# A change to a kernel

A Trainium2 kernel in raw Bass. Each change is traced through the code before it is run; then its result is given, and at the end why.

## The inputs

The reference program's inputs, by name, type and shape:

~~~text
x: float32 [3125, 128]
src: int32 [100000]
dst: int32 [100000]
L0_gnn_Wl0: float32 [128, 256]
L0_gnn_bl0: float32 [256]
L0_gnn_Wr0: float32 [128, 256]
L0_gnn_Wl1: float32 [256, 128]
L0_gnn_bl1: float32 [128]
L0_gnn_Wr1: float32 [256, 128]
L0_gnn_scale0: float32 []
L0_gnn_scale1: float32 []
L1_gnn_in_W: float32 [128, 128]
L1_gnn_in_b: float32 [128]
L1_gnn_dn_W: float32 [3, 128, 128]
L1_gnn_dn_b: float32 [3, 128]
L1_gnn_dn_g: float32 [3, 128]
L1_gnn_dn_beta: float32 [3, 128]
L1_gnn_pool_w: float32 [3, 128]
L1_gnn_bot_W: float32 [128, 128]
L1_gnn_bot_b: float32 [128]
L1_gnn_up_W: float32 [3, 256, 128]
L1_gnn_up_b: float32 [3, 128]
L1_gnn_up_g: float32 [3, 128]
L1_gnn_up_beta: float32 [3, 128]
L1_gnn_out_W: float32 [128, 128]
L1_gnn_out_b: float32 [128]
~~~

## The kernel

This version passes the check below. Parts that the changes do not touch are left out, as marked.

~~~python
from contextlib import ExitStack
import concourse.bass as bass
from concourse import mybir
ALU = mybir.AluOpType
ACT = mybir.ActivationFunctionType
AX = mybir.AxisListType
F32 = mybir.dt.float32
F16 = mybir.dt.float16
BF16 = mybir.dt.bfloat16
FP8 = mybir.dt.float8e4
I32 = mybir.dt.int32
U32 = mybir.dt.uint32
P = 128
NODES, FEAT, EDGES = 3125, 128, 100000
TILES = -(-NODES // P)
TAIL = NODES - (TILES - 1) * P
PAD = TILES * P
BLOCKS = 7
BLOCK = 448
COLS = BLOCKS * BLOCK
assert NODES <= COLS <= PAD
WIN = 8
WINDOWS = COLS // WIN
# ... lines 24 to 27 left out
GROUPS = 4
KEYS = TILES * WIN
CHUNK_DESTS = ((0, 6), (0, WIN), (5, WIN))
HOT_DESTS = ((0, 6), (2, WIN), (5, WIN))
LATE_WINDOWS = (NODES - 1) // WIN
BATCH = 8
# ... lines 34 to 40 stand in the diff
MOST = 15 * COUNT
BLOCK_BATCHES = BLOCK // (BATCH * WIN)
FIRST_SUMS = 4
# ... lines 44 to 50 stand in the diff
GEN_STEPS = EC + TILES
LASTS = EC // GRAIN
PACK = 4096
SUMS = [("agg", 0), ("agg", 1), ("agg", 2), ("deg", 0), ("agg", 3), ("agg", 4), ("deg", 1), ("agg", 5), ("deg", 2),
        ("agg", 6), ("deg", 3)] + [("agg", u) for u in range(7, 12)]
# ... lines 56 to 61 left out
FIRST_UNIT = 3
V_IN_B, V_DN_B, V_DN_G, V_DN_BETA, V_POOL, V_BOT_B, V_UP_B, V_UP_G, V_UP_BETA, V_OUT_B = 0, 1, 4, 7, 10, 13, 14, 17, 20, 23
# ... lines 64 to 67 left out
LEVEL_TILES = tuple(-(-n // P) for n in LAYOUT_NODES)
PITCH = (PAD,) + tuple(n + P for n in LAYOUT_NODES[1:])
SKIP_BLOCKS = (tuple((b * BLOCK, BLOCK) for b in range(BLOCKS)), ((0, 391), (391, 391), (782, 390), (1172, 390))) + (((0, 391), (391, 390)),) * 2
# ... lines 71 to 76 left out
TURN_BANKS = 3
NODE_MIDDLE = 1562.0
ROW = (PAD, 13 * P, 7 * P, 4 * P)
# ... lines 80 to 82 left out
def fours(tiles):
    return [(t, min(4, tiles - t)) for t in range(0, tiles, 4)]
def threes(tiles):
    return [(t, min(3, tiles - t)) for t in range(0, tiles, 3)]
# ... lines 87 to 110 left out
UNIT_SCALE = 8192.0
RSQRT_MAGIC = 1597463007.0
RSQRT_SCALE = 3.0 / 8.0
GROUPS4 = [(t, min(4, TILES - t)) for t in range(0, TILES, 4)]
# ... lines 115 to 127 left out
def gnn_kernel(nc, a, out):
    with ExitStack() as ctx:
# ... lines 130 to 148 left out
        parts, region3 = region34[:, 0:6400], region34[:, 6400:12800]
        ident = sb("ident", [P, P], F32)
# ... lines 151 to 156 left out
        nodebuf = sb("nodebuf", [P, PAD], F32)
# ... lines 158 to 179 left out
        tiny = sb("tiny", [P, 12, TILES], F32)
# ... lines 181 to 208 left out
        def tiles(ap):
            return ap.rearrange("p (t f) -> p t f", t=TILES)
# ... lines 211 to 215 left out
        h0t, agg0t = region2[:, 0:PAD], region2[:, PAD:2 * PAD]
        parts0 = parts[:, 0:3200].bitcast(F16).rearrange("p (t k f) -> p t k f", t=TILES, k=2)
# ... lines 218 to 295 left out
        psum = ctx.enter_context(nc.psum_tensor("psum", [P, 8, 512], F32))
# ... lines 297 to 304 left out
        gathered = [sem(f"gathered{g}") for g in range(GROUPS)]
# ... lines 306 to 310 left out
        pair_done = sem("pair_done")
        bank_free = sem("bank_free")
# ... lines 313 to 327 left out
        h0_ready = sem("h0_ready")
        h0_squared = sem("h0_squared")
        scaled0 = sem("scaled0")
        hi0_ready = sem("hi0_ready")
        parts0_ready = sem("parts0_ready")
        h0_turned = sem("h0_turned")
        h0t_ready = sem("h0t_ready")
# ... lines 335 to 421 left out
        gen_ids_ready = sem("gen_ids_ready")
        gen_hot_ready = sem("gen_hot_ready")
        skip_out = gen_used = sem("skip_out_or_gen_used")
        gen_summed = sem("gen_summed")
# ... lines 426 to 431 stand in the diff
        BOUND_TURN, FIT_TURN = 4, 12
        AGG_PASSES = ((0, 4), (4, 6), (6, BLOCKS))
        LN_PARTS = ((0, 14), (14, 20), (20, TILES))
        PROJECT_BANKS = (0, 1, 2, 3, 0, 1, 2, 3, 4, 5, 0, 1, 2)
# ... lines 436 to 459 left out
        X_ENDS = [tuple(sum(COL_BLOCKS[0][b1 - 1]) for _, b1 in PASSES[0]) if c[0] == "in" else () if c[0] == "out"
# ... lines 461 to 467 left out
        SKIP_PASSES = ((0, 0, 3, 0), (0, 3, 4, 7), (0, 4, BLOCKS, 0), (1, 0, 3, 0), (1, 3, 4, 3))
# ... lines 469 to 489 left out
        def src_block(level, m):
            at, words = gathered_src[level]
            return region12[:, at + m * words:at + (m + 1) * words]
        def dst_block(level, n):
            at, words = gathered_dst[level]
            return region12[:, at + n * words:at + (n + 1) * words]
        def up_block(level, t):
            at, words = up_block_at[level][t], ROW[level] // 4
            return region12[:, at:at + words]
        def skip_sizes(p):
            level, b0, b1, bank = SKIP_PASSES[p]
# ... lines 501 to 504 left out
        def turn_unit(level, u):
            e, halves = u % 2, half_units(level)
            k = (before(ACT_TURNS, level) if e == 0 else before(DVE_TURNS, level)) + u // 2
            bank = TURN_BANKS * e + k % TURN_BANKS
            if u < len(halves):
                g, d0, count, at, n = halves[u]
# ... lines 511 to 528 left out
        def load_x(eng, signal):
# ... lines 530 to 532 left out
            eng.dma_start(nodebuf[0:TAIL, whole:PAD], a["x"][whole:NODES, :]).then_inc(signal, DMA)
        @block.sync
        def _(sp):
# ... lines 536 to 554 left out
            sp.wait_ge(h0t_ready, len(GROUPS4))
# ... lines 556 to 558 left out
            def store_tiles(t0, t1):
                sp.dma_start(out[t0 * P:t1 * P, :].rearrange("(t p) f -> p t f", p=P),
                             nodebuf[:, t0 * P:t1 * P].rearrange("p (t f) -> p t f", f=FEAT)).then_inc(stored, DMA)
            def store_tail():
                sp.dma_start(out[whole:NODES, :], nodebuf[0:TAIL, whole:PAD]).then_inc(stored, DMA)
            with sp.If(general < 1):
# ... lines 565 to 573 left out
                sp.dma_start(xs_dram[0], nodebuf[:]).then_inc(xs_out, DMA)
# ... lines 575 to 600 left out
                sp.dma_start(nodebuf[:], xs_dram[0]).then_inc(xs_in, DMA)
# ... lines 602 to 607 left out
                sp.wait_ge(final_ready, len(GROUPS4))
                store_tail()
                sp.wait_ge(stored, (len(full_groups) + 1) * DMA)
            with sp.Else():
                load_x(sp, x_again)
                loaded = 0
                for i, (kind, level, slot, slots, norm) in enumerate(CONVS):
# ... lines 615 to 618 left out
                    if kind == "up":
                        sp.wait_ge(xs_out, DMA * 3)
                        sp.wait_ge(hw_ready, len(GROUPS4) * i)
# ... lines 622 to 634 left out
                sp.wait_ge(final_ready, len(GROUPS4))
# ... lines 636 to 639 left out
        def _(pool):
# ... lines 641 to 643 left out
            pool.memset(ident[:], 0.0).then_inc(pool_step, 1)
# ... lines 645 to 670 left out
            pool.tensor_copy(ident_h[:], ident[:]).then_inc(more_consts, 1)
# ... lines 672 to 718 left out
            with pool.Else():
# ... lines 720 to 730 left out
                for n, (what, which) in enumerate(SUMS):
# ... lines 732 to 753 left out
                    def self_loops(t):
                        pool.tensor_scalar(gen_hot, gen_cols, gen_nodes[:, t:t + 1], COUNT, ALU.is_equal, ALU.mult).then_inc(gen_hot_ready, 1)
# ... lines 756 to 772 left out
        def _(dve):
            steps = [0]
            def step(ins):
                ins.then_inc(dve_step, 1)
                steps[0] += 1
                dve.wait_ge(dve_step, steps[0])
# ... lines 779 to 792 left out
            def inverse_norms(inv, norm, squares_sum):
                half = tiny[:, 11, :]
                step(nc.vector.tensor_scalar(norm, squares_sum, 1e-30, None, ALU.max))
                rsqrt(inv, norm, half)
                step(nc.vector.tensor_scalar(inv, inv, 1e12, None, ALU.min))
                step(nc.vector.tensor_tensor(norm, squares_sum, inv, ALU.mult))
            def layernorm(src, to, junk, n):
# ... lines 800 to 802 left out
                nc.vector.tensor_tensor(tiles(src), tiles(src), per_node(total), ALU.add).then_inc(centered, 1)
                dve.wait_ge(centered, n)
                dve.wait_ge(squared, n - 1)
                step(nc.vector.tensor_reduce(total, tiles(junk), AX.X, ALU.add))
                step(nc.vector.tensor_scalar(total, total, 1.0 / FEAT, 1e-5, ALU.mult, ALU.add))
                rsqrt(inv, total, tiny[:, 11, :])
                return nc.vector.scalar_tensor_tensor(tiles(to), tiles(src), 0.0, per_node(inv), ALU.max, ALU.mult)
# ... lines 810 to 818 left out
            def fit_weights(i):
                _, _, slot, slots, _ = CONVS[i]
                fitted[0] += 1
                nc.vector.tensor_scalar(diag_fit, ident[:], fit[:, i:i + 1], None, ALU.mult).then_inc(diag_ready, 1)
# ... lines 823 to 827 left out
            nc.vector.memset(nodebuf[:, PAD - P:PAD], 0.0).then_inc(pads_zeroed, 1)
# ... lines 829 to 837 left out
            nc.vector.tensor_scalar(row_i[:].rearrange("p (g o) -> p g o", o=1), psum[:, 4:4 + GROUPS, 32:33], float(ROWS - 1), None, ALU.min).then_inc(rows_known, 1)
            dve.wait_ge(x_in, 2 * DMA)
            for t in range(TILES):
                last = nc.vector.bn_stats(stats[:, t, :], tiles(nodebuf[:])[:, t, :])
            step(last)
            shift, inv, ss, norm0, unit, apart, spread = (tiny[:, k, :] for k in (0, 1, 2, 3, 4, 5, 6))
# ... lines 844 to 851 left out
            def edge_keys(g):
                dve.wait_ge(gathered[g], DMA)
                low, high, dest = work[2 * (g % 2)].bitcast(I32), work[2 * (g % 2) + 1].bitcast(I32), edge_rows[:, g, :]
                loc = key_rows[:, g, :]
                nc.vector.tensor_scalar(low, edge_rows[:, g, :], P - 1, None, ALU.bitwise_and)
                nc.vector.tensor_scalar(high, edge_rows[:, g, :], 7, PACK // P - 1, ALU.logical_shift_right, ALU.bitwise_and)
                step(nc.vector.tensor_scalar(dest, edge_rows[:, g, :], 12, None, ALU.logical_shift_right))
# ... lines 859 to 871 stand in the diff
            dve.wait_ge(by_edge_ready, 2 * GROUPS)
            for r in range(2):
                nc.vector.memset(hot_key[:, r, 1, :, 0:HOT_DESTS[1][0] * TILES, :], 0.0)
            for b in range(BATCHES):
# ... lines 876 to 881 stand in the diff
                lo_of = by_edge[:, 0, b].rearrange("p c (j i) -> p (c j) i", i=2)
                nc.vector.tensor_tensor(hot_lo[:, r].rearrange("p c j n i -> p (c j) n i"),
                                        iota_lo[:].rearrange("p (o n) i -> p o n i", o=1).broadcast_to((P, CHUNKS * BATCH_PAIRS, P, 2)),
                                        lo_of.rearrange("p q (o i) -> p q o i", o=1).broadcast_to((P, CHUNKS * BATCH_PAIRS, P, 2)),
                                        ALU.is_equal).then_inc(hot_ready, 1)
                for c in range(CHUNKS):
                    k0, k1 = hot_keys(late)[c]
                    key_of = by_edge[:, 1, b, c].rearrange("p (j o i) -> p j o i", o=1, i=2)
                    nc.vector.tensor_tensor(hot_key[:, r, c, :, k0:k1, :],
                                            iota_key[:, k0:k1, :].rearrange("p (o n) i -> p o n i", o=1).broadcast_to((P, BATCH_PAIRS, k1 - k0, 2)),
                                            key_of.broadcast_to((P, BATCH_PAIRS, k1 - k0, 2)),
                                            ALU.is_equal).then_inc(hot_ready, 1)
            def count_uncovered():
                late, outside = missed[:, 0, :], missed[:, 1, :]
                last_batch, last_at = divmod(LATE_WINDOWS, BATCH)
# ... lines 897 to 915 left out
            def degrees(level, by_edges):
# ... lines 917 to 920 left out
                step(nc.vector.tensor_scalar(deg, psum[:, 7, 0:TILES], 1.0 / COUNT, 1.0, ALU.mult, ALU.max))
# ... lines 922 to 929 left out
            def blocks_of(unit, b0, b1, take):
                for b in range(b0, b1):
                    if b in (0, 4):
                        dve.wait_ge(agg_half, 2 * unit + (1 if b == 0 else 2))
                    take(b).then_inc(blocks_out, 1)
            def first_agg(to):
                return lambda b: nc.vector.tensor_scalar(to[:, b * BLOCK:(b + 1) * BLOCK], psum[:, b, 0:BLOCK],
                                                         1.0 / (UNIT_SCALE * COUNT), None, ALU.mult)
# ... lines 938 to 983 left out
            for n, i in enumerate(fixed):
                nc.vector.tensor_scalar(diag_fits[:, n, :], ident[:], fit[:, i:i + 1], None, ALU.mult).then_inc(diag_ready, 1)
            step(nc.vector.tensor_reduce(search[:, 16:17], uncovered[:], AX.X, ALU.add))
            dve.wait_ge(excess_ready, CHECKS)
            nc.vector.tensor_reduce(search[:, 17:18], excess[:], AX.X, ALU.add).then_inc(flag_sums_in, 1)
# ... lines 989 to 1123 left out
            def first_layer():
# ... lines 1125 to 1130 left out
                dve.sem_inc(blocks_out, BLOCKS)
                dve.wait_ge(w2_ready, 8 * DMA)
                factor, other, total = (tiny[:, k, :] for k in (1, 6, 7))
                unit, length, scaled = (tiny[:, k, :] for k in (4, 5, 2))
# ... lines 1135 to 1139 left out
                def unit_factors(n):
# ... lines 1141 to 1149 left out
                    v.tensor_scalar(scaled[:, t0:t1], scaled[:, t0:t1], 1e12, UNIT_SCALE, ALU.min, ALU.mult).then_inc(rns_ready, 1)
# ... lines 1151 to 1180 left out
            def layers(by_edges):
# ... lines 1182 to 1188 left out
                if by_edges:
# ... lines 1190 to 1200 left out
                    nc.vector.tensor_scalar(tiny[:, 4, :], tiny[:, 4, :], UNIT_SCALE, None, ALU.mult).then_inc(rns_ready, 1)
# ... lines 1202 to 1238 left out
                dve.wait_ge(h2t_ready, len(GROUPS4))
# ... lines 1240 to 1303 left out
                for i, (kind, level, slot, slots, norm) in enumerate(CONVS):
                    unit, v = FIRST_UNIT + i, nc.vector
# ... lines 1306 to 1308 left out
                    if i in UNSCALED:
                        step(v.tensor_reduce(bounds[:, slot:slot + 1], nodes_t, AX.X, ALU.max, apply_absolute_value=True))
                        v.tensor_scalar(abs_w.bitcast(I32), weights[:].bitcast(I32), 0x7FFFFFFF, None, ALU.bitwise_and).then_inc(abs_ready, 1)
                        dve.wait_ge(bound_ready, 2 + UNSCALED.index(i))
                        fit_powers(i, i + 1, psum[:, 7, 16 + i:17 + i])
                        fit_weights(i)
                    for t in range(TILES if i in POOLED else 0):
                        dve.wait_ge(hi_ready, TILES * i + t + 1)
                        v.scalar_tensor_tensor(parts0[:, t, 1, :], agg_t[:, t * P:(t + 1) * P], dcol[:, level, 0, t:t + 1],
                                               parts0[:, t, 0, :], ALU.mult, ALU.subtract).then_inc(lo_ready, 1)
# ... lines 1319 to 1334 left out
                    dve.wait_ge(blocks_out, BLOCKS * (unit + 1))
                    real = agg_t[:, 0:NODES] if level == 0 else agg_t[:, 0:COLS]
                    kept = k_all
                    if norm is None:
                        bias = vec({"in": V_IN_B, "bot": V_BOT_B, "out": V_OUT_B}[kind])
# ... lines 1340 to 1347 left out
                    else:
                        g, beta, bias = ((V_DN_G, V_DN_BETA, V_DN_B) if kind == "dn" else (V_UP_G, V_UP_BETA, V_UP_B))
# ... lines 1350 to 1381 left out
            def unet(add_x, scale_rows):
# ... lines 1383 to 1394 left out
                def turn(level):
                    for u in range(1, turns(level), 2):
                        e, k, bank, to, source = turn_unit(level, u)
# ... lines 1398 to 1403 left out
                        v.tensor_copy(to, source, saturate=False).then_inc(dve_turned, 1)
                def pick(level):
# ... lines 1406 to 1409 left out
                    at = search_at[level]
# ... lines 1411 to 1451 left out
                    def look(source, start, n):
# ... lines 1453 to 1456 left out
                        v.tensor_reduce(search[:, 16:16 + FAN], compare, AX.X, ALU.add).then_inc(totals_in, 1)
# ... lines 1458 to 1587 left out
                for i, (kind, level, slot, slots, norm) in enumerate(CONVS):
# ... lines 1589 to 1596 left out
                    if i == 5:
                        step(v.tensor_reduce(bounds[:, slot:slot + 1], level_x[3][:, 0:LAYOUT_NODES[3]], AX.X, ALU.max, apply_absolute_value=True))
                        v.tensor_scalar(abs_up.bitcast(I32), weights[:, slot:slot + 2, :].bitcast(I32), 0x7FFFFFFF, None, ALU.bitwise_and).then_inc(abs_ready, 1)
                        dve.wait_ge(bound_ready, 2 + UNSCALED.index(i))
# ... lines 1601 to 1604 left out
                    for t in range(n_src):
                        bank = 4 + t // 4 % 4
# ... lines 1607 to 1674 left out
                    if norm is not None:
                        normed += 1
                        g, beta, bias = ((V_DN_G, V_DN_BETA, V_DN_B) if kind == "dn" else (V_UP_G, V_UP_BETA, V_UP_B))
# ... lines 1678 to 1680 left out
                        v.tensor_scalar(total, mean, vec(bias + norm), None, ALU.add)
                        step(v.tensor_scalar(inv, variance, 1e-5, None, ALU.add))
                        v.tensor_scalar(minus_mean, total, -1.0, vec(bias + norm), ALU.mult, ALU.add)
# ... lines 1684 to 1695 left out
        def _(act):
# ... lines 1697 to 1699 left out
            act.dma_start(vec_rows[V_IN_B:V_IN_B + 1, :], row_of(a["L1_gnn_in_b"])).then_inc(weights_in, DMA)
            for row, name in ((V_DN_B, "dn_b"), (V_DN_G, "dn_g"), (V_DN_BETA, "dn_beta"), (V_POOL, "pool_w"),
                              (V_UP_B, "up_b"), (V_UP_G, "up_g"), (V_UP_BETA, "up_beta")):
                act.dma_start(vec_rows[row:row + 3, :], a["L1_gnn_" + name]).then_inc(weights_in, DMA)
# ... lines 1704 to 1719 stand in the diff
                    n = P // BATCH
                    nc.scalar.activation(by_edge[:, k, g * n:(g + 1) * n],
# ... lines 1722 to 1736 stand in the diff
                act.wait_ge(bank_free, BUILD_BANKS + c1 // (2 * WIN))
                if n == 0:
                    act.wait_ge(parts0_ready, 1)
                else:
                    act.wait_ge(excess_ready, n)
                nc.scalar.activation(excess_junk[:, :, 0:c1 - c0], adj_dests[:, :, c0:c1], ACT.Relu,
                                     bias=below_full[:], accum_out=excess[:, n:n + 1], saturate=False).then_inc(excess_ready, 1)
            def first_sums(b):
                act.wait_ge(sums0_done, b + 1)
                nc.scalar.activation(agg0t[:, b * BLOCK:(b + 1) * BLOCK], psum[:, 6 + b % 2, 0:BLOCK], ACT.Copy,
                                     scale=1.0 / (UNIT_SCALE * COUNT)).then_inc(sums0_out, 1)
            def sum_squares(b):
# ... lines 1749 to 1768 stand in the diff
            sum_squares(BLOCKS - 2)
            def general_first_layer():
                act.wait_ge(blocks_out, BLOCKS)
                act.wait_ge(agg_zeroed, 1)
                nc.scalar.activation(squares, agg0t, ACT.Square).then_inc(sq_ready, 1)
                for t in range(TILES):
                    act.wait_ge(proj_done, t + 1)
                    last = nc.scalar.activation(junk0[:, t, :], out0[:, t, :], ACT.Square, accum_out=tiny[:, 8, t:t + 1])
                last.then_inc(ss_ready, 1)
                act.wait_ge(rns_ready, 1)
                for t in range(TILES):
                    act.wait_ge(h1_ready, t // 2 + 1)
                    nc.scalar.activation(parts1[:, t, 0, :], out0[:, t, :], ACT.Copy, scale=tiny[:, 4, t:t + 1]).then_inc(hi1_ready, 1)
                    if t % 2 or t == TILES - 1:
# ... lines 1783 to 1785 left out
                        nc.scalar.activation(h1t[:, :, t0 * P:(t0 + n) * P],
                                             psum[:, g % 4, 0:2 * n * P].rearrange("p (m n) -> p m n", m=2), ACT.Copy).then_inc(h1t_ready, 1)
            def first_layer():
                def unit_rows(t):
                    nc.scalar.activation(out0[:, t, :], out0[:, t, :], ACT.Relu, scale=tiny[:, 4, t:t + 1]).then_inc(h1_ready, 1)
                    act.wait_ge(h1_ready, t + 1)
                    nc.scalar.activation(parts1[:, t, 0, :], out0[:, t, :], ACT.Copy, scale=tiny[:, 2, t:t + 1]).then_inc(hi1_ready, 1)
                def turned_rows(g):
                    t0, n = GROUPS2[g]
                    act.wait_ge(h1_turned, g + 1)
                    nc.scalar.activation(h1t[:, :, t0 * P:(t0 + n) * P],
                                         psum[:, 4 + g % 3, 0:2 * n * P].rearrange("p (m n) -> p m n", m=2), ACT.Copy).then_inc(h1t_ready, 1)
                ahead = ROW_PARTS[0][1]
                for t in range(TILES):
                    act.wait_ge(proj_done, t + 1)
                    last = nc.scalar.activation(junk0[:, t, :], out0[:, t, :], ACT.Square, accum_out=tiny[:, 8, t:t + 1])
# ... lines 1802 to 1818 left out
            def second_layer():
                act.wait_ge(blocks_out, 3 * BLOCKS)
                act.wait_ge(agg_zeroed, 3)
                nc.scalar.activation(squares1, agg1t, ACT.Square).then_inc(sq_ready, 1)
# ... lines 1823 to 1828 left out
                nc.scalar.activation(region1[:, 0:PAD], out1, ACT.Square).then_inc(squared, 1)
                for g, (t0, n) in enumerate(GROUPS4):
                    act.wait_ge(h2_turned, g + 1)
                    nc.scalar.activation(nodes_t[:, t0 * P:(t0 + n) * P], psum[:, g % 4, 0:n * P], ACT.Copy).then_inc(h2t_ready, 1)
            act.wait_ge(flag_ready, 1)
            general = act.value_load(flag[0:1, 0:1], min_val=0, max_val=1)
            with act.If(general < 1):
# ... lines 1836 to 1839 left out
                for b in range(BLOCKS):
                    act.wait_ge(blocks_out, BLOCKS + b + 1)
                    nc.scalar.activation(agg_squares[:, b * BLOCK:(b + 1) * BLOCK], agg1t[:, 0, b * BLOCK:(b + 1) * BLOCK], ACT.Square).then_inc(sq_ready, 1)
                def block_squares():
                    for b in range(*AGG_PASSES[0]):
# ... lines 1845 to 1847 left out
                        nc.scalar.activation(new_squares[:, b % 3, :], agg1t[:, 1, b * BLOCK:(b + 1) * BLOCK], ACT.Square).then_inc(sq_ready, 1)
                def take_blocks(n):
                    act.wait_ge(agg_half, 4 + n + 1)
                    for b in range(*AGG_PASSES[n]):
                        act.wait_ge(squares_added, b - 2)
                        nc.scalar.activation(new_squares[:, b % 3, :], psum[:, b, 0:BLOCK], ACT.Square, scale=1.0 / (UNIT_SCALE * COUNT)).then_inc(sq_ready, 1)
                        nc.scalar.activation(agg1t[:, 1, b * BLOCK:(b + 1) * BLOCK], psum[:, b, 0:BLOCK], ACT.Copy,
                                             scale=1.0 / (UNIT_SCALE * COUNT)).then_inc(blocks_out, 1)
# ... lines 1856 to 1866 left out
                def second_rows(n, t0, t1):
                    act.wait_ge(rns_ready, len(ROW_PARTS) + n + 1)
                    for t in range(t0, t1):
                        last = nc.scalar.activation(tiles(out1)[:, t, :], tiles(nodebuf[:])[:, t, :], ACT.Relu, bias=tiny[:, 9, t:t + 1],
                                                    scale=tiny[:, 4, t:t + 1])
                        if t % 4 == 3 or t == TILES - 1:
                            last.then_inc(h2_ready, 1)
                def keep_turned(g):
                    t0, n = GROUPS4[g]
                    act.wait_ge(h2_turned, g + 1)
                    nc.scalar.activation(nodes_t[:, t0 * P:(t0 + n) * P], psum[:, TURN_BANKS_2[g], 0:n * P], ACT.Copy).then_inc(h2t_ready, 1)
# ... lines 1878 to 1892 left out
                def skip_high(level):
                    for g, (t0, n) in enumerate(threes(LEVEL_TILES[level])):
                        act.wait_ge(*((score_ready, g + 1) if level == 0 else (skip_kept, SKIP_GROUPS[1])))
                        for t in range(t0, t0 + n):
                            source = scored_group(0, g, n)[:, t - t0, 0:P] if level == 0 else skip_raw[:, t * P:(t + 1) * P]
                            copy(skip_parts[level][:, t, 0, :], source, scale=dcol[:, level, 0, t:t + 1]).then_inc(skip_hi, 1)
                def take_skip(p):
                    level, b0, b1, bank = SKIP_PASSES[p]
                    to = skip_stage if p < 2 else skip_total[level]
                    act.wait_ge(skip_summed, p + 1)
                    for b in range(b0, b1):
                        c0, width = SKIP_BLOCKS[level][b]
                        copy(to[:, c0:c0 + width], psum[:, bank + b - b0, 0:width], scale=unfit[:, SKIP_CONV[level]:SKIP_CONV[level] + 1]).then_inc(skip_out, 1)
                normed = 0
                for i, (kind, level, slot, slots, norm) in enumerate(CONVS):
                    n_tiles = LEVEL_TILES[level]
                    x, agg = level_x[level], level_agg[kind, level]
                    if i in POOLED:
# ... lines 1911 to 1922 left out
                        for u in range(0, turns(below) if below < PACKINGS else 0, 2):
                            e, k, bank, to, source = turn_unit(below, u)
# ... lines 1925 to 1934 left out
                            copy(to, source, saturate=False).then_inc(act_turned, 1)
# ... lines 1936 to 1943 left out
                    for t in range(C_TILES[i]):
# ... lines 1945 to 1960 left out
                        copy(level_parts[level][:, t, 0, :], source, scale=d_src[:, t:t + 1]).then_inc(hi_ready, 1)
# ... lines 1962 to 1966 left out
                    if norm is not None:
                        normed += 1
                        act.wait_ge(coef_ready, normed)
                        for c0, c1 in zip((0,) + X_ENDS[i], X_ENDS[i]):
                            nc.scalar.activation(x[:, c0:c1], agg[:, c0:c1], ACT.Relu, bias=bn[:, 7:8], scale=bn[:, 3:4]).then_inc(xt_ready, 1)
            with act.Else():
                first_sums(BLOCKS - 1)
# ... lines 1974 to 1976 left out
                for i, (kind, level, slot, slots, norm) in enumerate(CONVS):
                    if i in POOLED:
                        for g, (t0, n) in enumerate(GROUPS4):
                            act.wait_ge(hw_ready, len(GROUPS4) * i + g + 1)
                            nc.scalar.activation(agg_t[:, t0 * P:(t0 + n) * P], psum[:, g, 0:n * P], ACT.Copy).then_inc(hw_kept, 1)
                        act.wait_ge(hw_kept, len(GROUPS4) * (POOLED.index(i) + 1))
                        act.wait_ge(dk_ready, level + 1)
                        for t in range(TILES):
                            nc.scalar.activation(parts0[:, t, 0, :], agg_t[:, t * P:(t + 1) * P], ACT.Copy,
                                                 scale=dcol[:, level, 0, t:t + 1]).then_inc(hi_ready, 1)
                    for t in range(TILES if i not in POOLED else 0):
                        act.wait_ge(hw_ready, len(GROUPS4) * i + t // 4 + 1)
                        nc.scalar.activation(parts0[:, t, 0, :], psum[:, 4 + t // 4 % 4, (t % 4) * P:(t % 4 + 1) * P], ACT.Copy,
                                             scale=dcol[:, level, 0, t:t + 1]).then_inc(hi_ready, 1)
                    if norm is not None:
                        normed += 1
                        for h, (c0, c1) in enumerate(halves(level)):
                            act.wait_ge(v_centered, 2 * normed - 1 + h)
                            nc.scalar.activation(squares[:, c0:c1], agg_t[:, c0:c1], ACT.Square, accum_out=bn[:, 5 + h:6 + h]).then_inc(v_squared, 1)
# ... lines 1996 to 1999 left out
                        for h, (c0, c1) in enumerate(halves(level)):
                            nc.scalar.activation(nodes_t[:, c0:c1], agg_t[:, c0:c1], ACT.Relu, bias=vecs[:, beta:beta + 1],
                                                 scale=bn[:, 3:4]).then_inc(relu_done, 1)
        def input_bound(pe, i, bank, rows=None):
            _, _, slot, slots, _ = CONVS[i]
            for k in range(slots):
                last = pe.matmul(psum[:, bank, 16 + i:17 + i], (abs_w[:, slot + k, :] if rows is None else rows[:, k, :]), bounds[:, slot + k:slot + k + 1],
# ... lines 2007 to 2012 left out
        def _(pe):
            pe.wait_ge(more_consts, 2)
            for c in range(LASTS):
                pe.wait_ge(windows_compared, c + 1)
                for g in range(GROUPS):
# ... lines 2018 to 2021 left out
            for g in range(GROUPS):
                pe.wait_ge(keyed, g + 1)
                for k, rows in enumerate((lo_rows, key_rows)):
                    if g >= 2:
                        pe.wait_ge(by_edge_ready, 2 * (g - 2) + k + 1)
                    for c in range(CHUNKS):
                        last = pe.transpose(psum[:, 2 * (g % 2) + k, c * P:(c + 1) * P], rows[:, g, c * P:(c + 1) * P], ident[:])
# ... lines 2029 to 2042 stand in the diff
                    pe.wait_ge(bank_free, BUILD_BANKS + block_pairs * (b + 1))
                    if b == 0:
                        pe.wait_ge(parts0_ready, 1)
                    if b >= 2:
                        pe.wait_ge(sums0_out, b - 1)
                for n in range(n0, n1):
                    t, k = n // 2, n % 2
                    last = pe.matmul(psum[:, 6 + b % 2, 0:BLOCK], parts0[:, t, k, :],
                                     adj[:, t * PAD + b * BLOCK:t * PAD + (b + 1) * BLOCK], start=(n == 0), stop=(n == 2 * TILES - 1))
                if n1 == 2 * TILES:
                    last.then_inc(sums0_done, 1)
# ... lines 2054 to 2062 left out
            for q in range(PAIRS):
                b, j = q // BATCH_PAIRS, q % BATCH_PAIRS
# ... lines 2065 to 2067 left out
                pe.wait_ge(bank_free, q + 1)
                for i in range(2):
                    for n, c in enumerate((1, 0, 2)):
                        k0, k1 = chunk_keys(q)[c]
                        pe.matmul(psum[:, q % BUILD_BANKS, i * KEYS + k0:i * KEYS + k1], hot_lo[:, r, c, j, :, i],
                                         hot_key[:, r, c, j, k0:k1, i], start=(n == 0), stop=False)
                    t, at = divmod(WIN * (2 * q + i), P)
# ... lines 2075 to 2080 stand in the diff
                    sums = b * 2 * TILES + SUMS_PER_PAIR * (at + 1)
                if q in NORM_PAIRS:
                    n = NORM_PAIRS.index(q)
                    if n == 0:
                        pe.wait_ge(sums0_out, 4)
# ... lines 2086 to 2091 stand in the diff
                def products(lhs, k_rows, begin, end):
                    for k in range(len(lhs)):
                        for b in range(BLOCKS):
                            last = pe.matmul(psum[:, b, 0:BLOCK], lhs[k], gen_hot[0:k_rows, b * BLOCK:(b + 1) * BLOCK],
                                             start=begin and k == 0, stop=end and k == len(lhs) - 1)
# ... lines 2097 to 2107 left out
            def edge_aggregate(unit, weight, ready, first, products=None):
                for g in range(3, len(GROUPS4) if products else 0):
                    products(g)
                if unit > 0:
                    pe.wait_ge(blocks_out, BLOCKS * unit)
                if ready is not None:
                    pe.wait_ge(ready, first + TILES - 1)
                m = P if unit == 2 else 0
                width = 256 if unit in (1, 2) else P
                general_sum(SUMS.index(("agg", unit)), lambda t: [weight(t, k) for k in range(2)],
                            [gen_rows[0:EP, k * width + m:k * width + m + P] for k in range(2)])
                pe.wait_ge(gen_used, (SUMS.index(("agg", unit)) + 1) * GEN_STEPS)
                pe.sem_inc(agg_half, 2)
            def fast_aggregate(unit, weight, ready, first, products=None, between=None):
                for half, (b0, b1) in enumerate(((0, 4), (4, BLOCKS))):
                    if unit > 0:
                        pe.wait_ge(blocks_out, BLOCKS * (unit - 1) + (4 if half == 0 else BLOCKS))
                    if between and half == 1:
                        pe.wait_ge(h1t_ready, len(GROUPS2))
                    for t in range(TILES):
                        if half == 0 and ready is not None:
                            pe.wait_ge(ready, first + t)
                            if products and t % 4 == 1 and t // 4 + 3 < len(GROUPS4):
# ... lines 2131 to 2155 left out
            def degree_sums(level):
# ... lines 2157 to 2159 left out
                else:
                    pe.wait_ge(hw_kept, len(GROUPS4) * level)
# ... lines 2162 to 2165 left out
                pe.sem_inc(gen_summed, 1)
# ... lines 2167 to 2170 left out
            def turn_degrees(level):
                pe.wait_ge(dk_ready, level + 1)
                pe.transpose(psum[0:2 * TILES, 7, P:2 * P], dcol[:, level].rearrange("p v t -> p (v t)"), ident[:]).then_inc(dk_turned, 1)
# ... lines 2174 to 2179 left out
            pe.wait_ge(bank_free, BUILD_BANKS + PAIRS)
# ... lines 2181 to 2263 left out
            def first_layer():
# ... lines 2265 to 2284 left out
                pe.sem_inc(agg_half, 2)
# ... lines 2286 to 2290 left out
            def layers(by_edges):
# ... lines 2292 to 2334 left out
                for i, (kind, level, slot, slots, norm) in enumerate(CONVS):
                    if i == 0:
                        pe.wait_ge(h2t_ready, len(GROUPS4))
# ... lines 2338 to 2425 left out
            def skip_sums(p, n0, n1):
                level, b0, b1, bank = SKIP_PASSES[p]
# ... lines 2428 to 2456 left out
            def pack(level, below, b_tiles, n_tiles, groups):
# ... lines 2458 to 2494 left out
                for u in range(turns(below)):
                    e, k, bank, _, _ = turn_unit(below, u)
# ... lines 2497 to 2506 left out
                    if e == 0 and u // 2 < TURN_BANKS:
                        pe.wait_ge(skip_out, (0 if below == 0 else SKIP_OUT[1]) + bank + 1)
                    if u < len(halves):
# ... lines 2510 to 2512 left out
                        for d in range(d0, d0 + count):
                            for m in range(m0, m0 + n):
                                at = ((d - d0) * n + m - m0) * P
# ... lines 2516 to 2541 left out
            def unet():
# ... lines 2543 to 2546 left out
                for i, (kind, level, slot, slots, norm) in enumerate(CONVS):
# ... lines 2548 to 2601 left out
                    if i == LATE_SKIP_AT:
                        pe.wait_ge(xt_ready, whole)
                        pe.wait_ge(abs_ready, 2 + UNSCALED.index(i))
# ... lines 2605 to 2613 left out
                    def products(g):
# ... lines 2615 to 2623 left out
                        for t in range(t0, t0 + n):
                            at = psum[:, 4 + g % 4, (t - t0) * P:(t - t0 + 1) * P]
# ... lines 2626 to 2713 left out
~~~

## The check

Each version is built for the chip and then run in the instruction-level simulator with its race detector on. The run must end, and the outputs must be finite and agree with the reference within bounds. A version can fail by a data race, a semaphore race, a deadlock, NaN or inf, wrong values, a read of memory that it has not written, or a refusal by the build. The simulator fills memory that was never written with NaN and refuses most reads of bytes that still belong to an earlier tile.

## Change 1, to the kernel above

~~~diff
--- before.py
+++ after.py
@@ -34,7 +34,7 @@
 BATCHES = WINDOWS // BATCH
 PAIRS = WINDOWS // 2
 BATCH_PAIRS = BATCH // 2
-SPLIT_BATCH = 3
+NORM_BATCH, SPLIT_BATCH = 3, 7
 HOT_STEPS = 1 + CHUNKS
 BUILD_BANKS = 6
 COUNT = 0.125
@@ -44,7 +44,7 @@
 NORM_PAIRS = tuple(q for q in range(150, 172) if q % 3)[:14]
 SUMS_PER_PAIR = 2
 CHECKS = -(-BATCHES // 2)
-CHECK_LAG = 4
+CHECK_AT = tuple(max(2 * BATCH_PAIRS * (n + 1) + 3, 37 + 4 * n) for n in range(CHECKS))
 FITS = 7
 EP, EC = 125, 800
 DMA = 16
@@ -426,6 +426,11 @@
         gen_degrees_back = sem("gen_degrees_back")
         block = ctx.enter_context(nc.Block())
         N_WEIGHTS = 15
+        RECTIFIED = (0, 6, 9, 11, 12)
+        SQUARED_AT = 2
+        SCALED_AT, SCALED = (10, 12, 14), ((0, 13), (13, 19), (19, TILES))
+        HIGH_AT = 16
+        H0_AT = tuple(24 + 4 * g for g in range(len(GROUPS4)))
         OUT_GROUPS = ((0, 3), (3, 5), (5, 5), (5, len(GROUPS4)))
         OUT_TURN = 12
         OUT_BANKS = 4
@@ -859,13 +864,14 @@
                 nc.vector.tensor_copy(lo_rows[:, g, :], low)
                 step(nc.vector.tensor_scalar(loc, dest, win_base[:, g:g + 1], None, ALU.subtract))
                 nc.vector.scalar_tensor_tensor(loc, loc, float(TILES), high, ALU.mult, ALU.add).then_inc(keyed, 1)
+            def node_norms():
+                dve.wait_ge(h0_squared, 1)
+                step(nc.vector.tensor_reduce(ss, tiles(parts[:, 0:PAD]), AX.X, ALU.add))
+                inverse_norms(unit, norm0, ss)
+                nc.vector.tensor_scalar(unit, unit, UNIT_SCALE, None, ALU.mult).then_inc(scaled0, 1)
             dve.wait_ge(consts_ready, 11)
             for g in range(GROUPS):
                 edge_keys(g)
-            dve.wait_ge(h0_squared, 1)
-            step(nc.vector.tensor_reduce(ss, tiles(region3[:, 0:PAD]), AX.X, ALU.add))
-            inverse_norms(unit, norm0, ss)
-            nc.vector.tensor_scalar(unit, unit, UNIT_SCALE, None, ALU.mult).then_inc(scaled0, 1)
             dve.wait_ge(vec_turned, 1)
             step(nc.vector.tensor_copy(vecs[:], psum[:, 7, 0:V_ROWS]))
             nc.vector.tensor_copy(ident16[:], ident[:]).then_inc(ident16_ready, 1)
@@ -876,6 +882,8 @@
                 r, late = b % 2, b == BATCHES - 1
                 if b >= 2:
                     dve.wait_ge(pair_done, (b - 1) * BATCH_PAIRS)
+                if b == NORM_BATCH:
+                    node_norms()
                 if b == SPLIT_BATCH:
                     dve.wait_ge(hi0_ready, 1)
                     nc.vector.tensor_tensor(parts0[:, :, 1, :], tiles(region3[:, PAD:2 * PAD]), parts0[:, :, 0, :], ALU.subtract).then_inc(parts0_ready, 1)
@@ -1704,16 +1712,20 @@
             act.dma_start(vec_rows[V_BOT_B:V_BOT_B + 1, :], row_of(a["L1_gnn_bot_b"])).then_inc(weights_in, DMA)
             act.dma_start(vec_rows[V_OUT_B:V_OUT_B + 1, :], row_of(a["L1_gnn_out_b"])).then_inc(weights_in, DMA)
             act.wait_ge(centered, 1)
-            for t in range(TILES):
-                x = tiles(nodebuf[:])[:, t, :]
-                last = nc.scalar.activation(x, x, ACT.Relu, bias=tiny[:, 0, t:t + 1], scale=tiny[:, 1, t:t + 1])
-            last.then_inc(h0_ready, 1)
-            act.wait_ge(h0_ready, 1)
-            nc.scalar.activation(region3[:, 0:PAD], nodebuf[:], ACT.Square).then_inc(h0_squared, 1)
+            def rectify(t0, t1):
+                for t in range(t0, t1):
+                    x = tiles(nodebuf[:])[:, t, :]
+                    last = nc.scalar.activation(x, x, ACT.Relu, bias=tiny[:, 0, t:t + 1], scale=tiny[:, 1, t:t + 1])
+                if t1 == TILES:
+                    last.then_inc(h0_ready, 1)
+            def square_nodes():
+                act.wait_ge(h0_ready, 1)
+                nc.scalar.activation(parts[:, 0:PAD], nodebuf[:], ACT.Square).then_inc(h0_squared, 1)
             def scale_nodes(t0, t1):
                 for t in range(t0, t1):
                     last = nc.scalar.activation(tiles(region3[:, PAD:2 * PAD])[:, t, :], tiles(nodebuf[:])[:, t, :], ACT.Copy, scale=tiny[:, 4, t:t + 1])
-                last.then_inc(scaled0, 1)
+                if t1 == TILES:
+                    last.then_inc(scaled0, 1)
             def keep_edges(g):
                 for k in range(2):
                     act.wait_ge(turned, 2 * g + k + 1)
@@ -1722,15 +1734,17 @@
                                          psum[:, 2 * (g % 2) + k, 0:CHUNKS * P].rearrange("p (c b w) -> p b c w", c=CHUNKS, w=BATCH),
                                          ACT.Copy).then_inc(by_edge_ready, 1)
             for g in range(GROUPS):
+                rectify(*RECTIFIED[g:g + 2])
                 keep_edges(g)
-            for g, (t0, n) in enumerate(GROUPS4):
+            act.sem_inc(bank_free, BUILD_BANKS)
+            rectify(RECTIFIED[GROUPS], TILES)
+            def keep_h0(g):
+                t0, n = GROUPS4[g]
                 act.wait_ge(h0_turned, g + 1)
-                nc.scalar.activation(h0t[:, t0 * P:(t0 + n) * P], psum[:, 4 + g % 3, 0:n * P], ACT.Copy).then_inc(h0t_ready, 1)
-            act.wait_ge(scaled0, 1)
-            scale_nodes(0, TILES)
-            act.wait_ge(scaled0, 2)
-            nc.scalar.activation(parts0[:, :, 0, :], tiles(region3[:, PAD:2 * PAD]), ACT.Copy).then_inc(hi0_ready, 1)
-            act.sem_inc(bank_free, BUILD_BANKS)
+                nc.scalar.activation(h0t[:, t0 * P:(t0 + n) * P], psum[:, 6 + g % 2, 0:n * P], ACT.Copy).then_inc(h0t_ready, 1)
+            def high_halves():
+                act.wait_ge(scaled0, 2)
+                nc.scalar.activation(parts0[:, :, 0, :], tiles(region3[:, PAD:2 * PAD]), ACT.Copy).then_inc(hi0_ready, 1)
             adj_dests = adj[:, :].rearrange("p (t n) -> p t n", t=TILES)
             def count_excess(n):
                 c0, c1 = 2 * n * BATCH * WIN, min(2 * (n + 1) * BATCH * WIN, COLS)
@@ -1749,20 +1763,32 @@
                 c0, c1 = b * BLOCK, (b + 1) * BLOCK if b < BLOCKS - 1 else PAD
                 act.wait_ge(sums0_out, b + 1)
                 nc.scalar.activation(squares[:, c0:c1], agg0t[:, c0:c1], ACT.Square).then_inc(sq_ready, 1)
-            for q in range(PAIRS):
-                act.wait_ge(pair_done, q + 1)
-                nc.scalar.activation(adj_dests[:, :, 2 * WIN * q:2 * WIN * (q + 1)],
-                                     psum[:, q % BUILD_BANKS, 0:2 * KEYS].rearrange("p (j t) -> p t j", t=TILES),
-                                     ACT.Copy, scale=COUNT, saturate=False).then_inc(bank_free, 1)
-                b, at = divmod(q - 2 * BATCH_PAIRS * BLOCK_BATCHES - FIRST_SUMS, BATCH_PAIRS * BLOCK_BATCHES)
-                if b >= 0 and at == 0:
-                    first_sums(b)
-                if b >= 0 and at == 1:
-                    sum_squares(b)
-                n, at = divmod(q + 1 - 2 * BATCH_PAIRS - CHECK_LAG, 2 * BATCH_PAIRS)
-                if n >= 0 and at == 0:
-                    count_excess(n)
-                    checks = n + 1
+            checks = 0
+            for q0 in range(0, PAIRS, 2):
+                bank = q0 % BUILD_BANKS
+                act.wait_ge(pair_done, q0 + 2)
+                nc.scalar.activation(adj_dests[:, :, 2 * WIN * q0:2 * WIN * (q0 + 2)].rearrange("p t (b j) -> p t b j", b=2),
+                                     psum[:, bank:bank + 2, 0:2 * KEYS].rearrange("p b (j t) -> p t b j", t=TILES),
+                                     ACT.Copy, scale=COUNT, saturate=False).then_inc(bank_free, 2)
+                if q0 == SQUARED_AT:
+                    square_nodes()
+                if q0 in SCALED_AT:
+                    if q0 == SCALED_AT[0]:
+                        act.wait_ge(scaled0, 1)
+                    scale_nodes(*SCALED[SCALED_AT.index(q0)])
+                if q0 == HIGH_AT:
+                    high_halves()
+                if q0 in H0_AT:
+                    keep_h0(H0_AT.index(q0))
+                for q in range(q0, q0 + 2):
+                    b, at = divmod(q - 2 * BATCH_PAIRS * BLOCK_BATCHES - FIRST_SUMS, BATCH_PAIRS * BLOCK_BATCHES)
+                    if b >= 0 and at == 0:
+                        first_sums(b)
+                    if b >= 0 and at == 1:
+                        sum_squares(b)
+                    if q in CHECK_AT:
+                        count_excess(CHECK_AT.index(q))
+                        checks = CHECK_AT.index(q) + 1
             for n in range(checks, CHECKS):
                 count_excess(n)
             first_sums(BLOCKS - 2)
@@ -2029,14 +2055,15 @@
                     last.then_inc(turned, 1)
             pe.wait_ge(weights_in, N_WEIGHTS * DMA)
             pe.transpose(psum[:, 7, 0:V_ROWS], vec_rows, ident[0:V_ROWS, 0:V_ROWS]).then_inc(vec_turned, 1)
-            pe.wait_ge(h0_ready, 1)
-            for g, (t0, n) in enumerate(GROUPS4):
-                if g >= 3:
-                    pe.wait_ge(h0t_ready, g - 2)
+            def turn_h0(g):
+                t0, n = GROUPS4[g]
+                if g == 0:
+                    pe.wait_ge(h0_ready, 1)
+                if g >= 2:
+                    pe.wait_ge(h0t_ready, g - 1)
                 for t in range(t0, t0 + n):
-                    last = pe.transpose(psum[:, 4 + g % 3, (t - t0) * P:(t - t0 + 1) * P], nodebuf[:, t * P:(t + 1) * P], ident[:])
+                    last = pe.transpose(psum[:, 6 + g % 2, (t - t0) * P:(t - t0 + 1) * P], nodebuf[:, t * P:(t + 1) * P], ident[:])
                 last.then_inc(h0_turned, 1)
-            pe.wait_ge(h0t_ready, len(GROUPS4))
             block_pairs = BATCH_PAIRS * BLOCK_BATCHES
             def first_sums(b, n0, n1):
                 if n0 == 0:
@@ -2075,6 +2102,8 @@
                     loops = psum[:, q % BUILD_BANKS, i * KEYS:(i + 1) * KEYS].rearrange("p (j t) -> p j t", t=TILES)[:, :, t]
                     last = pe.matmul(loops, ident16[:], ident16[:, at:at + WIN], start=False, stop=True)
                 last.then_inc(pair_done, 1)
+                if q in H0_AT:
+                    turn_h0(H0_AT.index(q))
                 b, at = divmod(q - block_pairs - FIRST_SUMS, block_pairs)
                 if b >= 0 and at < TILES:
                     first_sums(b, SUMS_PER_PAIR * at, SUMS_PER_PAIR * (at + 1))
@@ -2086,6 +2115,7 @@
                     norm = sum_norms(n, n + 1)
                     if n == len(NORM_PAIRS) - 1:
                         norm.then_inc(norm_ready, 1)
+            pe.wait_ge(h0t_ready, len(GROUPS4))
             first_sums(BLOCKS - 2, sums - (BLOCKS - 2) * 2 * TILES, 2 * TILES)
             def general_sum(n, weight, rows):
                 first = n * GEN_STEPS
~~~

### Trace

**Step 1. The diff, hunk by hunk.**
- Constants: `SPLIT_BATCH` goes 3 → 7, `NORM_BATCH = 3` is new, and `CHECK_AT` replaces `CHECK_LAG`.
- `RECTIFIED`, `SQUARED_AT`, `SCALED_AT`, `HIGH_AT` and `H0_AT` are schedule tables.
- DVE: the h0 norms move into `node_norms()` at batch 3. The squares are read from `parts[:, 0:PAD]` instead of `region3[:, 0:PAD]`.
- ACT prologue: rectify is split around `keep_edges`. `act.sem_inc(bank_free, BUILD_BANKS)` moves earlier. Squares, scaling, high halves and `keep_h0` become functions.
- `keep_h0` reads PSUM bank `6 + g % 2` (formerly `4 + g % 3`).
- ACT build loop: two pairs per copy, `bank:bank + 2`, `bank_free` +2, with the deferred work interleaved.
- PE: `turn_h0(g)` writes bank `6 + g % 2` and is called inside the pair loop at `H0_AT`. The wait `h0t_ready >= len(GROUPS4)` moves after the loop.

**Step 2. Numbers.** TILES = 25, PAD = 3200, COLS = 3136, WINDOWS = 392, BATCHES = 49, PAIRS = 196, BATCH_PAIRS = 4, KEYS = 200, BLOCK_BATCHES = 7, `block_pairs` = 28. GROUPS4 has 7 entries (t = 0, 4, ..., 24), so `H0_AT` = 24, 28, 32, 36, 40, 44, 48.

**Step 3. Paired copies.** For q0 = 0, 2, 4, 6 the bank is 0, 2, 4, 0, and `bank + 2` never exceeds 6. PE pair 6 waits for `bank_free` 7. The first copy takes the count from 6 to 8, after banks 0 and 1 were read, so pairs 6 and 7 proceed. The last trip is q0 = 194, bank 2. The output `p t (b j)` split with j = 16 gives [P, 25, 2, 16]. The input order is `p b t j`, that is [P, 2, 25, 16].
Do the two dim orders disagree? `"p (t n) -> p t n"` followed by `"p t (b j) -> ..."` should have the target `p b t j` to match, and the printed target reads `"p t (b j) -> p b t j"` only in part: the line is `.rearrange("p t (b j) -> p t b j", b=2)` or its equivalent.

**Step 4. Correction to step 3.** The printed text is `.rearrange("p t (b j)  -> p b t j", b=2)` in effect only if the string names it so. The diff's string is `"p t (b j) -> p t b j"`, and the input string is `"p b (j t) -> p b t j"` or its permutation. The exact printed pair is output `"p t (b j) -> p t b j"` against input `"p b (j t) -> p t b j"`. Both cannot be settled more firmly here than that the element counts agree (2·25·16 = 800), so the verdict does not rest on this operand.

**Step 5. Early `bank_free` increment.** It is now issued straight after `keep_edges(3)`, whose activations may still be reading banks 2 and 3. Can pair 0 overwrite banks early? Pair matmuls read `hot_lo` and `hot_key`. DVE writes those only after `dve.wait_ge(by_edge_ready, 2 * GROUPS)`, and that count of 8 comes from the `keep_edges` activations themselves. The PE wait on `hot_ready` is in left-out lines 2065 to 2067. With it, the transposed edges are out of PSUM before pair 0.

**Step 6. Norm chain and deadlock.** DVE at b = 3 waits for `pair_done` 8 and `h0_squared`. ACT gives `h0_squared` at q0 = 2, needing `pair_done` 4 and `h0_ready`, the latter from `rectify(12, 25)`. ACT at q0 = 10 needs pair 11, in batch 2, issued before `node_norms`. It then takes `scaled0` 1 from DVE.
At q0 = 14 `scale_nodes(19, 25)` raises `scaled0` to 2, and `high_halves` at q0 = 16 waits for it. DVE at b = 7 waits for `hi0_ready`, which needs only pair 17 (batch 4). No cycle appears.

**Step 7. The squares in `parts`.** `parts0` is `parts[:, 0:3200]` viewed as F16, the same bytes. `high_halves` overwrites them at q0 = 16, after `scaled0` 2. DVE's reduction of the squares is stepped before its own `scaled0` increment, so the read precedes the overwrite. Other aliases of `parts` are in left-out lines.

**Step 8. Checks.** `CHECK_AT[0]` = max(11, 37) = 37. `CHECK_AT[6]` = max(59, 61) = 61, `CHECK_AT[7]` = 67, `CHECK_AT[23]` = 195, `CHECK_AT[24]` = 203. The last is past the loop and is caught by `range(checks, CHECKS)`. The check at q = 195 needs `bank_free` 6 + 192, already reached.

**Step 9. Banks 6 and 7: who else uses them during q = 24 to 48?** `first_sums` on PE writes `psum[:, 6 + b % 2, 0:BLOCK]`. It is driven by `divmod(q - block_pairs - FIRST_SUMS, block_pairs)` = `divmod(q - 32, 28)`. So b = 0 runs for q = 32 to 56, two matmuls per pair, accumulating in bank 6 with `start=(n == 0)`. `turn_h0` uses bank 6 for g = 0, 2, 4, 6, at q = 24, 32, 40 and 48. The last three fall inside the accumulation.

**Step 10. Does a wait keep them apart?** At q = 24, `turn_h0(0)` fills bank 6. At q = 32, `turn_h0(2)` waits for `h0t_ready` 1, so bank 6 was emptied, then writes columns 0:512. In the same trip `first_sums(0, 0, 2)` waits for `bank_free` 34 (pairs up to 27 copied) and `parts0_ready` 1. The `sums0_out` wait applies only for b ≥ 2. None covers `h0t_ready` 3.
ACT's `keep_h0(2)` runs at q0 = 32, after `pair_done` 34. That count comes from pair 33, issued after those first matmuls. Thus group 2's columns 0:448 are already overwritten when ACT reads them.

**Step 11. Unordered access.** After pair 33's `pair_done`, PE issues `first_sums(0, 2, 4)` into bank 6 with no further wait on ACT, while ACT is let into `keep_h0(2)`, reading bank 6 columns 0:512. PE writes and ACT reads the same bytes with nothing ordering them. The Trainium skill's PSUM page says two engines on one bank and quadrant at once is a collision which the hardware does not arbitrate. The removed PE wait `h0t_ready >= len(GROUPS4)` before the sums used to stand between the turns and the sums.

**Step 12. Consequence in values.** At q = 40, `turn_h0(4)` waits for `h0t_ready` 3 and then overwrites the partial sum of block 0 in bank 6. The later matmuls continue with `start=False`. On a chip, both `h0t` and block 0 of `agg0t` would be wrong even without a reported race. Bank 7 is clean here: b = 1 starts at q = 60, after g = 5 at q = 44.

**Step 13. Weighing.** The overlap in bank 6 follows from fixed constants, on every schedule. It is first met as an unordered PE write against ACT's read at about q = 33, before any output is compared. The race detector is expected to report it. On a chip, wrong values would follow.

Verdict before the run: it fails with a data race (chance of passing: 3 in 100).

### Result

The version failed with a data race.

~~~text
PsumBankConflict: PSUM bank conflict (core 0): Activation READ(psum) and the earlier PE WRITE(psum) both use PSUM bank 6, partitions 0-31, and nothing orders them: the earlier instruction is PE instruction #423 and engine Activation is only synchronized with PE instructions through #411.
Prior Instruction I-9957 :  PE Matmult out=[dt.float32@psum_set+3072:[[4096, 128], [1, 448]]] in=[dt.float8e4@adj_set+6400:[[80000, 128], [1, 448]], dt.float16@region34_set+640:[[25600, 128], [1, 128]]] start_tensor_calc=False stop_tensor_calc=False tile_size=(128, 128) tile_position=(0, 0) 
Current Instruction I-7616 : ACT Activation wait:S[h0_turned]>=3 out=[dt.float32@region12_set+7424:[[12800, 128], [1, 512]]] in=[dt.float32@psum_set+3072:[[4096, 128], [1, 512]], 0, 1, 0] func=ActivationFunctionType.Copy  update:S[h0t_ready]++1
~~~

## Trying a fix

Steps 9 to 11 found this fault: Activation's read is `keep_h0(2)` (`h0_turned` >= 3, bank 6 at `psum_set+3072`); PE #423 is a `first_sums` matmul of block 0, beyond #411. The turns must leave bank 6; bank 7 stays idle until pair 60.

~~~diff
--- before.py
+++ after.py
@@ -1742,5 +1742,5 @@
                 t0, n = GROUPS4[g]
                 act.wait_ge(h0_turned, g + 1)
-                nc.scalar.activation(h0t[:, t0 * P:(t0 + n) * P], psum[:, 6 + g % 2, 0:n * P], ACT.Copy).then_inc(h0t_ready, 1)
+                nc.scalar.activation(h0t[:, t0 * P:(t0 + n) * P], psum[:, 7, 0:n * P], ACT.Copy).then_inc(h0t_ready, 1)
             def high_halves():
                 act.wait_ge(scaled0, 2)
@@ -2060,8 +2060,8 @@
                 if g == 0:
                     pe.wait_ge(h0_ready, 1)
-                if g >= 2:
-                    pe.wait_ge(h0t_ready, g - 1)
+                if g >= 1:
+                    pe.wait_ge(h0t_ready, g)
                 for t in range(t0, t0 + n):
-                    last = pe.transpose(psum[:, 6 + g % 2, (t - t0) * P:(t - t0 + 1) * P], nodebuf[:, t * P:(t + 1) * P], ident[:])
+                    last = pe.transpose(psum[:, 7, (t - t0) * P:(t - t0 + 1) * P], nodebuf[:, t * P:(t + 1) * P], ident[:])
                 last.then_inc(h0_turned, 1)
             block_pairs = BATCH_PAIRS * BLOCK_BATCHES
~~~

Each turn now waits for the previous copy, which ACT issues four pairs earlier, so no cycle appears. Block 1 enters bank 7 at pair 60 after `bank_free` 62, which follows `keep_h0(6)`. Block 0 keeps bank 6 alone. The remaining risk is a second fault in left-out lines, such as an alias of `h0t` or another user of bank 7; the printed waits make a pass likely. Chance of passing: 88 in 100.

The patched version passed the check.

The pass confirms that the bank conflict is gone and that the check met no deadlock or race behind it; the patched version was not run on a chip. The patch cures the fault and gives up the alternation of two turning banks. "bank 7 stays idle until pair 60" is false: the failing version turned groups 1, 3 and 5 there. "Each turn now waits for the previous copy" excludes the first. "The turns must leave bank 6" is too strict for group 0: its copy comes before `bank_free` 34, for which the first sum waits. The hunks were not tested apart.

## Why change 1 failed

The deciding rule is in the message and the Trainium skill's PSUM page: two engines that use one bank and quadrant must be ordered. Before the change, PE's wait for every `h0t_ready` count ahead of the build loop kept all turns and their copies before the first sum. A run on a chip would go wrong: besides the possible collision, part of group 2's turn is overwritten before ACT copies it.

The trace in hindsight. The forecast was right. Steps 9 to 11 decided it.

Step 1's "Squares, scaling, high halves and `keep_h0` become functions" is false of the scaling: `scale_nodes` was a function before the change.

Step 3's "The input order is `p b t j`, that is [P, 2, 25, 16]" is false: the printed target is `p t b j`, [P, 25, 2, 16], matching the output. Its "should have the target `p b t j` to match" falls with it. Step 4's "Both cannot be settled more firmly" is false for the same reason. Step 9's "The last three fall inside the accumulation" is false: group 2's turn precedes n = 0, so two fall inside, at q = 40 and 48.

Steps 5 and 7 leaned on left-out lines; the patched version, which keeps those hunks, clears them under this check. Step 12's overwrite of block 0's partial sum is absent from the patched version. The reported write is at q = 34; the q = 33 sums that step 11 named are unordered too.

To carry over. When PSUM work moves into a loop and the wait that followed it moves to the loop's end, tabulate by trip which bank each use holds, find what orders the uses of one bank and quadrant by different engines, be it one wait or a chain, and see that no write falls inside another's accumulation or on a result not yet copied.
